# A change to a kernel

A Trainium2 kernel in Tile. Each change is traced through the code before it is run; then its result is given, and at the end why.

## The inputs

From the reference program:

~~~python
kernel_name = 'mk_cond_resid_d1_seqx_r2_c37050'
_drawn_inputs = setup_inputs
def setup_inputs(seed: int=0):
    np.random.seed(seed)
    _w = jnp.asarray
    def _rec_inputs():
        import jax
        import jax.numpy as jnp
        _rk = jax.random.key(seed)
        x = 7.22e-05 + 1 * jax.random.normal(jax.random.fold_in(_rk, 1), (8, 512, 1024), jnp.float32)
        _lenS = 512 - jax.random.randint(jax.random.fold_in(_rk, 7), (8,), 0, max(1, 512 // 4) + 1, jnp.int32)
        _lenS2 = 512 - jax.random.randint(jax.random.fold_in(_rk, 8), (8,), 0, max(1, 512 // 4) + 1, jnp.int32)
        cond_2048 = jax.random.bernoulli(jax.random.fold_in(_rk, 11), 0.5063, (8, 1024)).astype(jnp.float32)
        return (x, cond_2048)
    x, cond_2048 = _rec_inputs()
    def _L0_cond_setup():
        import jax, jax.numpy as jnp
        import numpy as np
        NH = 8
        NEG = -1e+30
        key = jax.random.key(seed)
        k1, k2, k3, k4 = jax.random.split(key, 4)
        B, D, T = (4, 512, 1024)
        x = jax.random.normal(k1, (B, D, T), dtype=jnp.float32)
        mask = jax.random.randint(k2, (B, T), 0, 2).astype(jnp.float32)
        lim = float(np.sqrt(6.0 / (D + D)))
        Wq = jax.random.uniform(k3, (D, D), dtype=jnp.float32, minval=-lim, maxval=lim)
        Wo = jax.random.uniform(k4, (D, D), dtype=jnp.float32, minval=-lim, maxval=lim)
        return {'x': x, 'mask': mask, 'Wq': Wq, 'Wo': Wo}
    _L0_cond_all = _L0_cond_setup()
    _L0_cond_in = {k: v for k, v in _L0_cond_all.items() if k in ('Wq', 'Wo')}
    del _L0_cond_all
    return {'x': x, 'cond_2048': cond_2048, 'L0_cond_Wq': _L0_cond_in['Wq'], 'L0_cond_Wo': _L0_cond_in['Wo']}
def setup_inputs(seed=0):
    import zlib
    import numpy as np
    out = dict(_drawn_inputs(seed))
    spreads = {}
    factors = {}
    for name, (base, spread) in spreads.items():
        noise = np.random.default_rng([zlib.crc32(name.encode()), seed]).standard_normal(out[name].shape)
        drawn = base * np.exp(spread * noise) if base else spread * noise
        out[name] = jnp.asarray(drawn.astype(out[name].dtype))
    for name, factor in factors.items():
        out[name] = (out[name] * factor).astype(out[name].dtype)
    return out
~~~

## The kernel

This version passes the check below.

~~~python
import math
from collections import deque
from contextlib import ExitStack
import concourse.bass as bass
import concourse.tile as tile
from concourse import mybir
from concourse.masks import make_identity
from concourse._compat import with_exitstack
F32 = mybir.dt.float32
AF = mybir.ActivationFunctionType
ALU = mybir.AluOpType
AX = mybir.AxisListType
PSUM = bass.MemoryType.PSUM
NH = 8
NEG = -1e30
@with_exitstack
def kernel_body(
    ctx: ExitStack,
    tc: tile.TileContext,
    x: bass.AP,
    mask: bass.AP,
    wq: bass.AP,
    wo: bass.AP,
    out: bass.AP,
):
    nc = tc.nc
    B, D, T = x.shape
    P = 128
    DK = D // NH
    SCALE = 1.0 / math.sqrt(DK)
    ND = D // P
    NT = T // P
    NB = 512
    NN = T // NB
    R = DK
    const = ctx.enter_context(tc.tile_pool(name="const", bufs=1))
    xp = ctx.enter_context(tc.tile_pool(name="xp", bufs=3))
    p2 = ctx.enter_context(tc.tile_pool(name="p2", bufs=2))
    p3 = ctx.enter_context(tc.tile_pool(name="p3", bufs=3))
    ps_s = ctx.enter_context(tc.tile_pool(name="ps_s", bufs=2, space=PSUM))
    ps_t = ctx.enter_context(tc.tile_pool(name="ps_t", bufs=3, space=PSUM))
    ps_v = ctx.enter_context(tc.tile_pool(name="ps_v", bufs=1, space=PSUM))
    ident = const.tile([P, P], F32, name="ident")
    make_identity(nc, ident)
    wqT = const.tile([P, ND, D], F32, name="wqT")
    woT = const.tile([P, ND, D], F32, name="woT")
    xs, masks, pens = {}, {}, {}
    def load_batch(b):
        xt = xp.tile([P, ND, T], F32, tag="x", name=f"x_{b}")
        for c in range(ND):
            nc.sync.dma_start(xt[:, c, :], x[b, c * P : (c + 1) * P, :])
        cb = p2.tile([P, T], F32, tag="cb", name=f"cb_{b}")
        nc.sync.dma_start(cb, mask[b].partition_broadcast(P))
        pen = p2.tile([P, T], F32, tag="pen", name=f"pen_{b}")
        nc.gpsimd.tensor_scalar(
            pen[R : R + 1, :], cb[R : R + 1, :], 1.0, -NEG, ALU.subtract, ALU.mult
        )
        xs[b], masks[b], pens[b] = xt, cb, pen
    def load_weights(w, wT, nm):
        wn = p2.tile([P, ND, D], F32, tag="wn", name=f"{nm}_n", bufs=1)
        nc.sync.dma_start(wn, w.rearrange("(c p) d -> p c d", p=P))
        for dc in range(ND):
            pt = ps_t.tile([P, NB], F32, tag="t", name=f"{nm}_t{dc}")
            for ec in range(ND):
                nc.tensor.transpose(
                    pt[:, ec * P : (ec + 1) * P], wn[:, ec, dc * P : (dc + 1) * P], ident
                )
            nc.any.tensor_copy(wT[:, dc, :], pt)
    pairs = {}
    def prep_tasks(b, pr):
        qT = p2.tile([P, T], F32, tag="qT", name=f"qT_{b}_{pr}")
        ka = p2.tile([R + 1, 2, T], F32, tag="ka", name=f"ka_{b}_{pr}")
        qa = p2.tile([R + 1, 2, T], F32, tag="qa", name=f"qa_{b}_{pr}")
        v = p2.tile([P, NT, P], F32, tag="v", name=f"v_{b}_{pr}")
        pairs[b, pr] = (ka, qa, v)
        cb, pen = masks[b], pens[b]
        def rows():
            for j in range(2):
                nc.gpsimd.tensor_copy(ka[R : R + 1, j, :], pen[R : R + 1, :])
                nc.gpsimd.tensor_copy(qa[R : R + 1, j, :], cb[R : R + 1, :])
        def project(n):
            cols = slice(n * NB, (n + 1) * NB)
            pq = ps_t.tile([P, NB], F32, tag="t", name=f"pq_{b}_{pr}_{n}")
            for dc in range(ND):
                nc.tensor.matmul(
                    pq,
                    wqT[:, dc, pr * P : (pr + 1) * P],
                    xs[b][:, dc, cols],
                    start=(dc == 0),
                    stop=(dc == ND - 1),
                )
            nc.scalar.copy(qT[:, cols], pq)
            for j in range(2):
                h = slice(j * DK, (j + 1) * DK)
                nc.vector.tensor_tensor(ka[0:DK, j, cols], qT[h, cols], cb[h, cols], ALU.mult)
            nc.gpsimd.tensor_scalar(qa[0:DK, :, cols], ka[0:DK, :, cols], SCALE, None, ALU.mult)
        def values(g):
            pv = ps_t.tile([P, NB], F32, tag="t", name=f"pv_{b}_{pr}_{g}")
            for i in range(NB // P):
                t = g * (NB // P) + i
                nc.tensor.transpose(pv[:, i * P : (i + 1) * P], qT[:, t * P : (t + 1) * P], ident)
            nc.vector.tensor_copy(
                v[:, g * (NB // P) : (g + 1) * (NB // P), :].rearrange("p a b -> p (a b)"), pv
            )
        tasks = [rows] + [lambda n=n: project(n) for n in range(NN)]
        return tasks + [lambda g=g: values(g) for g in range(NN)]
    def scores(u):
        b, pr, j, qc = u
        ka, qa, _ = pairs[b, pr]
        s = ps_s.tile([P, T], F32, tag="s", name="s_%d_%d_%d_%d" % u)
        for n in range(NN):
            nc.tensor.matmul(
                s[:, n * NB : (n + 1) * NB],
                qa[:, j, qc * P : (qc + 1) * P],
                ka[:, j, n * NB : (n + 1) * NB],
                start=True,
                stop=True,
            )
        nmax = p3.tile([P, 1], F32, tag="nmax", name="nmax_%d_%d_%d_%d" % u)
        nc.vector.tensor_reduce(nmax, s, AX.X, ALU.max, negate=True)
        if qc == 0:
            sums[b, pr, j] = p2.tile([P, NT], F32, tag="sum", name=f"sum_{b}_{pr}_{j}")
        e = p3.tile([P, T], F32, tag="e", name="e_%d_%d_%d_%d" % u)
        nc.scalar.activation(
            e, s, AF.Exp, bias=nmax, accum_out=sums[b, pr, j][:, qc : qc + 1]
        )
        es[u] = e
    def turn(u):
        e = es.pop(u)
        eT = p3.tile([P, NT, P], F32, tag="eT", name="eT_%d_%d_%d_%d" % u)
        for g in range(NN):
            pt = ps_t.tile([P, NB], F32, tag="t", name="pt_%d_%d_%d_%d_" % u + str(g))
            for i in range(NB // P):
                k = g * (NB // P) + i
                nc.tensor.transpose(pt[:, i * P : (i + 1) * P], e[:, k * P : (k + 1) * P], ident)
            dst = eT[:, g * (NB // P) : (g + 1) * (NB // P), :].rearrange("p a b -> p (a b)")
            if g == 0:
                nc.vector.tensor_copy(dst, pt)
            else:
                nc.scalar.copy(dst, pt)
        eTs[u] = eT
    def attend(u):
        b, pr, j, qc = u
        eT = eTs.pop(u)
        v = pairs[b, pr][2]
        if qc == 0:
            avs[b, pr, j] = ps_v.tile([P, NT, DK], F32, tag="av", name=f"av_{b}_{pr}_{j}")
        av = avs[b, pr, j]
        for k in range(NT):
            nc.tensor.matmul(
                av[:, qc, :],
                eT[:, k, :],
                v[:, k, j * DK : (j + 1) * DK],
                start=(k == 0),
                stop=(k == NT - 1),
            )
        if qc < NT - 1:
            return
        del avs[b, pr, j]
        rinv = p2.tile([P, NT], F32, tag="rinv", name=f"rinv_{b}_{pr}_{j}")
        nc.vector.reciprocal(rinv, sums.pop((b, pr, j)))
        if j == 0:
            cxs[b, pr] = p2.tile([P, NT, P], F32, tag="cx", name=f"cx_{b}_{pr}")
        cx = cxs[b, pr]
        nc.vector.tensor_tensor(
            cx[:, :, j * DK : (j + 1) * DK],
            av,
            rinv.unsqueeze(2).to_broadcast([P, NT, DK]),
            ALU.mult,
        )
        if j == 0:
            return
        del cxs[b, pr], pairs[b, pr]
        if pr == 0:
            cTs[b] = p2.tile([P, ND, T], F32, tag="cT", name=f"cT_{b}")
        extra.extend(lambda g=g: turn_context(b, pr, cx, g) for g in range(NN))
        if pr == ND - 1:
            extra.extend(lambda ec=ec, n=n: output(b, ec, n) for ec in range(ND) for n in range(NN))
    def turn_context(b, pr, cx, g):
        pc = ps_t.tile([P, NB], F32, tag="t", name=f"pc_{b}_{pr}_{g}")
        for i in range(NB // P):
            nc.tensor.transpose(pc[:, i * P : (i + 1) * P], cx[:, g * (NB // P) + i, :], ident)
        nc.vector.tensor_copy(cTs[b][:, pr, g * NB : (g + 1) * NB], pc)
    def output(b, ec, n):
        cols = slice(n * NB, (n + 1) * NB)
        po = ps_t.tile([P, NB], F32, tag="t", name=f"po_{b}_{ec}_{n}")
        for dc in range(ND):
            nc.tensor.matmul(
                po,
                woT[:, dc, ec * P : (ec + 1) * P],
                cTs[b][:, dc, cols],
                start=(dc == 0),
                stop=(dc == ND - 1),
            )
        o = p3.tile([P, NB], F32, tag="o", name=f"o_{b}_{ec}_{n}")
        nc.vector.tensor_tensor(o, po, xs[b][:, ec, cols], ALU.add)
        nc.gpsimd.dma_start(out[b, ec * P : (ec + 1) * P, cols], o)
    sums, es, eTs, avs, cxs, cTs = {}, {}, {}, {}, {}, {}
    extra = deque()
    order = [(b, pr) for b in range(B) for pr in range(ND)]
    load_weights(wq, wqT, "wq")
    load_batch(0)
    for task in prep_tasks(*order[0]):
        task()
    load_weights(wo, woT, "wo")
    units = [(b, pr, j, qc) for b, pr in order for j in range(2) for qc in range(NT)]
    for i in range(len(units) + 2):
        if i < len(units):
            b, pr, j, qc = units[i]
            if j == 0 and qc == 0:
                if pr == 0 and b + 1 < B:
                    load_batch(b + 1)
                nxt = order.index((b, pr)) + 1
                if nxt < len(order):
                    extra.extend(prep_tasks(*order[nxt]))
            scores(units[i])
        if 1 <= i <= len(units):
            turn(units[i - 1])
        if i >= 2:
            attend(units[i - 2])
        if extra:
            extra.popleft()()
    while extra:
        extra.popleft()()
_INS = ['x', 'cond_2048', 'L0_cond_Wq', 'L0_cond_Wo']
_OUTS = [((8, 512, 1024), 'float32')]
def kernel(**inputs):
    import numpy as _np
    import concourse.bacc as _bacc
    import concourse.tile as _tile
    from concourse import mybir as _mybir
    from concourse.bass_utils import run_bass_kernel_spmd as _run
    nc = _bacc.Bacc("TRN2", target_bir_lowering=False, num_devices=1)
    arrays, args = {}, []
    for name in _INS:
        a = _np.ascontiguousarray(inputs[name])
        arrays[f"in_{name}_dram"] = a
        args.append(nc.dram_tensor(f"in_{name}_dram", a.shape, _mybir.dt.from_np(a.dtype), kind="ExternalInput").ap())
    for i, (shape, dtype) in enumerate(_OUTS):
        dt = _mybir.dt.from_np(_np.dtype(dtype))
        args.append(nc.dram_tensor(f"out_{i}_dram", shape, dt, kind="ExternalOutput").ap())
    with _tile.TileContext(nc) as tc:
        kernel_body(tc, *args)
    r = _run(nc, [arrays], core_ids=[0])
    got = tuple(r.results[0][f"out_{i}_dram"] for i in range(len(_OUTS)))
    return got[0]
~~~

## The check

Each version is built for the chip and then run in the instruction-level simulator with its race detector on. The run must end, and the outputs must be finite and agree with the reference within bounds. A version can fail by a data race, a semaphore race, a deadlock, NaN or inf, wrong values, a read of memory that it has not written, or a refusal by the build. The simulator fills memory that was never written with NaN and refuses most reads of bytes that still belong to an earlier tile. Tile gives a tile its slot at its first write; tiles of one tag take their slots in the order in which the code first writes them, while other ready work may be reordered; a deadlock over slots is found when the kernel is built.

## Change 1, to the kernel above

~~~diff
--- before.py
+++ after.py
@@ -9,10 +9,11 @@
 F32 = mybir.dt.float32
 AF = mybir.ActivationFunctionType
 ALU = mybir.AluOpType
-AX = mybir.AxisListType
 PSUM = bass.MemoryType.PSUM
+DRAM = bass.MemoryType.DRAM
 NH = 8
 NEG = -1e30
+BIG = 3.0e38
 @with_exitstack
 def kernel_body(
     ctx: ExitStack,
@@ -32,196 +33,238 @@
     NT = T // P
     NB = 512
     NN = T // NB
-    R = DK
+    G = NB // P
     const = ctx.enter_context(tc.tile_pool(name="const", bufs=1))
-    xp = ctx.enter_context(tc.tile_pool(name="xp", bufs=3))
-    p2 = ctx.enter_context(tc.tile_pool(name="p2", bufs=2))
-    p3 = ctx.enter_context(tc.tile_pool(name="p3", bufs=3))
-    ps_s = ctx.enter_context(tc.tile_pool(name="ps_s", bufs=2, space=PSUM))
-    ps_t = ctx.enter_context(tc.tile_pool(name="ps_t", bufs=3, space=PSUM))
-    ps_v = ctx.enter_context(tc.tile_pool(name="ps_v", bufs=1, space=PSUM))
+    sb = ctx.enter_context(tc.tile_pool(name="sb", bufs=2))
+    ps = ctx.enter_context(tc.tile_pool(name="ps", bufs=2, space=PSUM))
+    dr = ctx.enter_context(tc.tile_pool(name="dr", bufs=2, space=DRAM))
     ident = const.tile([P, P], F32, name="ident")
     make_identity(nc, ident)
     wqT = const.tile([P, ND, D], F32, name="wqT")
     woT = const.tile([P, ND, D], F32, name="woT")
-    xs, masks, pens = {}, {}, {}
+    def bank(name):
+        return ps.tile([P, NB], F32, tag="t", name=name, bufs=3)
+    turns = [0]
+    def evict(dst, src):
+        turns[0] += 1
+        if turns[0] % 2:
+            nc.scalar.copy(dst, src)
+        else:
+            nc.vector.tensor_copy(dst, src)
+    xs, cqs, ncs, npens = {}, {}, {}, {}
     def load_batch(b):
-        xt = xp.tile([P, ND, T], F32, tag="x", name=f"x_{b}")
+        xs[b] = []
         for c in range(ND):
-            nc.sync.dma_start(xt[:, c, :], x[b, c * P : (c + 1) * P, :])
-        cb = p2.tile([P, T], F32, tag="cb", name=f"cb_{b}")
-        nc.sync.dma_start(cb, mask[b].partition_broadcast(P))
-        pen = p2.tile([P, T], F32, tag="pen", name=f"pen_{b}")
-        nc.gpsimd.tensor_scalar(
-            pen[R : R + 1, :], cb[R : R + 1, :], 1.0, -NEG, ALU.subtract, ALU.mult
-        )
-        xs[b], masks[b], pens[b] = xt, cb, pen
+            xt = sb.tile([P, T], F32, tag="x", name=f"x_{b}_{c}", bufs=2 * ND)
+            nc.sync.dma_start(xt, x[b, c * P : (c + 1) * P, :])
+            xs[b].append(xt)
+        cq = sb.tile([P, NT], F32, tag="cq", name=f"cq_{b}")
+        with nc.allow_non_contiguous_dma(reason="a column of the mask"):
+            nc.sync.dma_start(cq, mask[b].rearrange("(t p) -> p t", p=P))
+        n = sb.tile([P, T], F32, tag="nc", name=f"nc_{b}")
+        nc.sync.dma_start(n, mask[b].partition_broadcast(P))
+        npen = sb.tile([P, T], F32, tag="npen", name=f"npen_{b}")
+        nc.gpsimd.tensor_scalar(npen, n, -1.0, NEG, ALU.add, ALU.mult)
+        nc.gpsimd.tensor_scalar(n, n, -SCALE, None, ALU.mult)
+        cqs[b], ncs[b], npens[b] = cq, n, npen
     def load_weights(w, wT, nm):
-        wn = p2.tile([P, ND, D], F32, tag="wn", name=f"{nm}_n", bufs=1)
+        wn = sb.tile([P, ND, D], F32, tag="eT", name=f"{nm}_n")
         nc.sync.dma_start(wn, w.rearrange("(c p) d -> p c d", p=P))
         for dc in range(ND):
-            pt = ps_t.tile([P, NB], F32, tag="t", name=f"{nm}_t{dc}")
+            pt = bank(f"{nm}_t{dc}")
             for ec in range(ND):
                 nc.tensor.transpose(
                     pt[:, ec * P : (ec + 1) * P], wn[:, ec, dc * P : (dc + 1) * P], ident
                 )
-            nc.any.tensor_copy(wT[:, dc, :], pt)
+            evict(wT[:, dc, :], pt)
     pairs = {}
     def prep_tasks(b, pr):
-        qT = p2.tile([P, T], F32, tag="qT", name=f"qT_{b}_{pr}")
-        ka = p2.tile([R + 1, 2, T], F32, tag="ka", name=f"ka_{b}_{pr}")
-        qa = p2.tile([R + 1, 2, T], F32, tag="qa", name=f"qa_{b}_{pr}")
-        v = p2.tile([P, NT, P], F32, tag="v", name=f"v_{b}_{pr}")
-        pairs[b, pr] = (ka, qa, v)
-        cb, pen = masks[b], pens[b]
-        def rows():
-            for j in range(2):
-                nc.gpsimd.tensor_copy(ka[R : R + 1, j, :], pen[R : R + 1, :])
-                nc.gpsimd.tensor_copy(qa[R : R + 1, j, :], cb[R : R + 1, :])
-        def project(n):
+        qT = sb.tile([P, T], F32, tag="qT", name=f"qT_{b}_{pr}")
+        kT = sb.tile([P, T], F32, tag="kT", name=f"kT_{b}_{pr}")
+        v = sb.tile([P, NT, P], F32, tag="v", name=f"v_{b}_{pr}", bufs=3)
+        pairs[b, pr] = (qT, kT, v)
+        pq = {}
+        def project(n, dcs):
             cols = slice(n * NB, (n + 1) * NB)
-            pq = ps_t.tile([P, NB], F32, tag="t", name=f"pq_{b}_{pr}_{n}")
-            for dc in range(ND):
+            if dcs[0] == 0:
+                pq[n] = bank(f"pq_{b}_{pr}_{n}")
+            for dc in dcs:
                 nc.tensor.matmul(
-                    pq,
+                    pq[n],
                     wqT[:, dc, pr * P : (pr + 1) * P],
-                    xs[b][:, dc, cols],
+                    xs[b][dc][:, cols],
                     start=(dc == 0),
                     stop=(dc == ND - 1),
                 )
-            nc.scalar.copy(qT[:, cols], pq)
+            if dcs[-1] < ND - 1:
+                return
+            nc.vector.tensor_copy(qT[:, cols], pq.pop(n))
+            nc.gpsimd.tensor_tensor(kT[:, cols], qT[:, cols], ncs[b][:, cols], ALU.mult)
+        def values(g):
+            pv = bank(f"pv_{b}_{pr}_{g}")
+            for i in range(G):
+                t = g * G + i
+                nc.tensor.transpose(pv[:, i * P : (i + 1) * P], qT[:, t * P : (t + 1) * P], ident)
+            evict(v[:, g * G : (g + 1) * G, :].rearrange("p a b -> p (a b)"), pv)
+        tasks = [
+            lambda n=n, h=h: project(n, list(range(h * ND // 2, (h + 1) * ND // 2)))
+            for n in range(NN)
+            for h in range(2)
+        ]
+        return tasks + [lambda g=g: values(g) for g in range(NT // G)]
+    ss, ls, eTs, sums, avs, rbs, cTs = {}, {}, {}, {}, {}, {}, {}
+    def scores(u):
+        b, pr, qc = u
+        qT, kT, _ = pairs[b, pr]
+        nm = "%d_%d_%d" % u
+        s = [ps.tile([P, T], F32, tag="s", name=f"s_{nm}_{j}") for j in range(2)]
+        for n in range(NN):
             for j in range(2):
                 h = slice(j * DK, (j + 1) * DK)
-                nc.vector.tensor_tensor(ka[0:DK, j, cols], qT[h, cols], cb[h, cols], ALU.mult)
-            nc.gpsimd.tensor_scalar(qa[0:DK, :, cols], ka[0:DK, :, cols], SCALE, None, ALU.mult)
-        def values(g):
-            pv = ps_t.tile([P, NB], F32, tag="t", name=f"pv_{b}_{pr}_{g}")
-            for i in range(NB // P):
-                t = g * (NB // P) + i
-                nc.tensor.transpose(pv[:, i * P : (i + 1) * P], qT[:, t * P : (t + 1) * P], ident)
-            nc.vector.tensor_copy(
-                v[:, g * (NB // P) : (g + 1) * (NB // P), :].rearrange("p a b -> p (a b)"), pv
+                nc.tensor.matmul(
+                    s[j][:, n * NB : (n + 1) * NB],
+                    qT[h, qc * P : (qc + 1) * P],
+                    kT[h, n * NB : (n + 1) * NB],
+                    start=True,
+                    stop=True,
+                )
+        ss[u] = s
+        ls[u] = [None, None]
+        if qc % G == 0:
+            sums[b, pr, qc // G] = sb.tile([P, 2, G], F32, tag="sum", name=f"sum_{nm}", bufs=3)
+    def logits(u, j):
+        b, pr, qc = u
+        nm = "%d_%d_%d_%d" % (*u, j)
+        l = sb.tile([P, T], F32, tag="l", name=f"l_{nm}", bufs=4)
+        least = sb.tile([P, 1], F32, tag="least", name=f"least_{nm}", bufs=4)
+        nc.vector.tensor_tensor_reduce(
+            l, ss[u][j], npens[b], cqs[b][:, qc : qc + 1], BIG, ALU.add, ALU.min, least
+        )
+        ls[u][j] = (l, least)
+    def exponents(u, j):
+        b, pr, qc = u
+        l, least = ls[u][j]
+        acc = sums[b, pr, qc // G]
+        nc.scalar.activation(
+            l, l, AF.Exp, bias=least, scale=-1.0, accum_out=acc[:, j, qc % G : qc % G + 1]
+        )
+    def turn(u, j, g):
+        b, pr, qc = u
+        half = (b, pr, qc // G)
+        if half not in eTs:
+            eTs[half] = sb.tile([P, 2, NT, NB], F32, tag="eT", name="eT_%d_%d_%d" % half)
+        e = ls[u][j][0]
+        pt = bank("pt_%d_%d_%d_%d_%d" % (*u, j, g))
+        for i in range(G):
+            k = g * G + i
+            nc.tensor.transpose(pt[:, i * P : (i + 1) * P], e[:, k * P : (k + 1) * P], ident)
+        q = qc % G
+        evict(
+            eTs[half][:, j, g * G : (g + 1) * G, q * P : (q + 1) * P],
+            pt.rearrange("p (a b) -> p a b", a=G),
+        )
+    def shares(half):
+        b, pr, hf = half
+        nm = "%d_%d_%d" % half
+        acc = sums.pop(half)
+        pt = bank(f"pr_{nm}")
+        nc.tensor.transpose(pt[: 2 * G, :P], acc.rearrange("p a b -> p (a b)"), ident)
+        ri = sb.tile([2 * G, P], F32, tag="ri", name=f"ri_{nm}")
+        nc.vector.reciprocal(ri, pt[: 2 * G, :P])
+        row = dr.tile([2, NB], F32, tag="row", name=f"row_{nm}")
+        nc.sync.dma_start(row.rearrange("j (g p) -> (j g) p", p=P), ri)
+        rb = sb.tile([P, NB], F32, tag="rb", name=f"rb_{nm}")
+        for j in range(2):
+            nc.sync.dma_start(rb[j * DK : (j + 1) * DK, :], row[j].partition_broadcast(DK))
+        rbs[half] = rb
+    def attend(half, k):
+        b, pr, hf = half
+        nm = "%d_%d_%d" % half
+        v = pairs[b, pr][2]
+        if k == 0:
+            avs[half] = ps.tile([P, NB], F32, tag="av", name=f"av_{nm}", bufs=1)
+        av = avs[half]
+        for j in range(2):
+            h = slice(j * DK, (j + 1) * DK)
+            nc.tensor.matmul(
+                av[h, :], v[:, k, h], eTs[half][:, j, k, :], start=(k == 0), stop=(k == NT - 1)
             )
-        tasks = [rows] + [lambda n=n: project(n) for n in range(NN)]
-        return tasks + [lambda g=g: values(g) for g in range(NN)]
-    def scores(u):
-        b, pr, j, qc = u
-        ka, qa, _ = pairs[b, pr]
-        s = ps_s.tile([P, T], F32, tag="s", name="s_%d_%d_%d_%d" % u)
-        for n in range(NN):
-            nc.tensor.matmul(
-                s[:, n * NB : (n + 1) * NB],
-                qa[:, j, qc * P : (qc + 1) * P],
-                ka[:, j, n * NB : (n + 1) * NB],
-                start=True,
-                stop=True,
+        if k < NT - 1:
+            return
+        if hf == 0:
+            cTs[b, pr] = sb.tile([P, T], F32, tag="cT", name=f"cT_{b}_{pr}", bufs=ND + 2)
+        nc.vector.tensor_tensor(
+            cTs[b, pr][:, hf * NB : (hf + 1) * NB], av, rbs.pop(half), ALU.mult
+        )
+        del avs[half], eTs[half]
+        if hf == NN - 1 and pr == ND - 1:
+            extra.extend(
+                lambda ec=ec, n=n, h=h: output(b, ec, n, h)
+                for ec in range(ND)
+                for n in range(NN)
+                for h in range(2)
             )
-        nmax = p3.tile([P, 1], F32, tag="nmax", name="nmax_%d_%d_%d_%d" % u)
-        nc.vector.tensor_reduce(nmax, s, AX.X, ALU.max, negate=True)
-        if qc == 0:
-            sums[b, pr, j] = p2.tile([P, NT], F32, tag="sum", name=f"sum_{b}_{pr}_{j}")
-        e = p3.tile([P, T], F32, tag="e", name="e_%d_%d_%d_%d" % u)
-        nc.scalar.activation(
-            e, s, AF.Exp, bias=nmax, accum_out=sums[b, pr, j][:, qc : qc + 1]
-        )
-        es[u] = e
-    def turn(u):
-        e = es.pop(u)
-        eT = p3.tile([P, NT, P], F32, tag="eT", name="eT_%d_%d_%d_%d" % u)
-        for g in range(NN):
-            pt = ps_t.tile([P, NB], F32, tag="t", name="pt_%d_%d_%d_%d_" % u + str(g))
-            for i in range(NB // P):
-                k = g * (NB // P) + i
-                nc.tensor.transpose(pt[:, i * P : (i + 1) * P], e[:, k * P : (k + 1) * P], ident)
-            dst = eT[:, g * (NB // P) : (g + 1) * (NB // P), :].rearrange("p a b -> p (a b)")
-            if g == 0:
-                nc.vector.tensor_copy(dst, pt)
-            else:
-                nc.scalar.copy(dst, pt)
-        eTs[u] = eT
-    def attend(u):
-        b, pr, j, qc = u
-        eT = eTs.pop(u)
-        v = pairs[b, pr][2]
-        if qc == 0:
-            avs[b, pr, j] = ps_v.tile([P, NT, DK], F32, tag="av", name=f"av_{b}_{pr}_{j}")
-        av = avs[b, pr, j]
-        for k in range(NT):
-            nc.tensor.matmul(
-                av[:, qc, :],
-                eT[:, k, :],
-                v[:, k, j * DK : (j + 1) * DK],
-                start=(k == 0),
-                stop=(k == NT - 1),
-            )
-        if qc < NT - 1:
-            return
-        del avs[b, pr, j]
-        rinv = p2.tile([P, NT], F32, tag="rinv", name=f"rinv_{b}_{pr}_{j}")
-        nc.vector.reciprocal(rinv, sums.pop((b, pr, j)))
-        if j == 0:
-            cxs[b, pr] = p2.tile([P, NT, P], F32, tag="cx", name=f"cx_{b}_{pr}")
-        cx = cxs[b, pr]
-        nc.vector.tensor_tensor(
-            cx[:, :, j * DK : (j + 1) * DK],
-            av,
-            rinv.unsqueeze(2).to_broadcast([P, NT, DK]),
-            ALU.mult,
-        )
-        if j == 0:
-            return
-        del cxs[b, pr], pairs[b, pr]
-        if pr == 0:
-            cTs[b] = p2.tile([P, ND, T], F32, tag="cT", name=f"cT_{b}")
-        extra.extend(lambda g=g: turn_context(b, pr, cx, g) for g in range(NN))
-        if pr == ND - 1:
-            extra.extend(lambda ec=ec, n=n: output(b, ec, n) for ec in range(ND) for n in range(NN))
-    def turn_context(b, pr, cx, g):
-        pc = ps_t.tile([P, NB], F32, tag="t", name=f"pc_{b}_{pr}_{g}")
-        for i in range(NB // P):
-            nc.tensor.transpose(pc[:, i * P : (i + 1) * P], cx[:, g * (NB // P) + i, :], ident)
-        nc.vector.tensor_copy(cTs[b][:, pr, g * NB : (g + 1) * NB], pc)
-    def output(b, ec, n):
+    pos = {}
+    def output(b, ec, n, h):
         cols = slice(n * NB, (n + 1) * NB)
-        po = ps_t.tile([P, NB], F32, tag="t", name=f"po_{b}_{ec}_{n}")
-        for dc in range(ND):
+        if h == 0:
+            pos[b, ec, n] = bank(f"po_{b}_{ec}_{n}")
+        po = pos[b, ec, n]
+        for dc in range(h * ND // 2, (h + 1) * ND // 2):
             nc.tensor.matmul(
                 po,
                 woT[:, dc, ec * P : (ec + 1) * P],
-                cTs[b][:, dc, cols],
+                cTs[b, dc][:, cols],
                 start=(dc == 0),
                 stop=(dc == ND - 1),
             )
-        o = p3.tile([P, NB], F32, tag="o", name=f"o_{b}_{ec}_{n}")
-        nc.vector.tensor_tensor(o, po, xs[b][:, ec, cols], ALU.add)
+        if h == 0:
+            return
+        o = sb.tile([P, NB], F32, tag="o", name=f"o_{b}_{ec}_{n}", bufs=3)
+        nc.vector.tensor_tensor(o, po, xs[b][ec][:, cols], ALU.add)
         nc.gpsimd.dma_start(out[b, ec * P : (ec + 1) * P, cols], o)
-    sums, es, eTs, avs, cxs, cTs = {}, {}, {}, {}, {}, {}
     extra = deque()
     order = [(b, pr) for b in range(B) for pr in range(ND)]
-    load_weights(wq, wqT, "wq")
-    load_batch(0)
-    for task in prep_tasks(*order[0]):
-        task()
-    load_weights(wo, woT, "wo")
-    units = [(b, pr, j, qc) for b, pr in order for j in range(2) for qc in range(NT)]
-    for i in range(len(units) + 2):
-        if i < len(units):
-            b, pr, j, qc = units[i]
-            if j == 0 and qc == 0:
-                if pr == 0 and b + 1 < B:
-                    load_batch(b + 1)
-                nxt = order.index((b, pr)) + 1
-                if nxt < len(order):
-                    extra.extend(prep_tasks(*order[nxt]))
-            scores(units[i])
-        if 1 <= i <= len(units):
-            turn(units[i - 1])
-        if i >= 2:
-            attend(units[i - 2])
-        if extra:
+    units = [(b, pr, qc) for b, pr in order for qc in range(NT)]
+    with tc.manual_schedule():
+        load_weights(wq, wqT, "wq")
+        load_batch(0)
+        for task in prep_tasks(*order[0]):
+            task()
+        load_weights(wo, woT, "wo")
+        attending = deque()
+        for i in range(len(units) + 2 * G):
+            new = units[i] if i < len(units) else None
+            old = units[i - 1] if 1 <= i <= len(units) else None
+            if new:
+                b, pr, qc = new
+                if qc == 0:
+                    if pr == 1 and b + 1 < B:
+                        load_batch(b + 1)
+                    nxt = order.index((b, pr)) + 1
+                    if nxt < len(order):
+                        extra.extend(prep_tasks(*order[nxt]))
+                scores(new)
+            for t in range(4):
+                j, g = divmod(t, 2)
+                if old:
+                    turn(old, j, g)
+                if new and g == 0:
+                    logits(new, j)
+                if new and g == 1:
+                    exponents(new, j)
+                if t % 2 == 0 and attending:
+                    attend(*attending.popleft())
+                if t % 2 == 1 and extra:
+                    extra.popleft()()
+            if old and old[2] % G == G - 1:
+                half = (old[0], old[1], old[2] // G)
+                shares(half)
+                attending.extend((half, k) for k in range(NT))
+            if old:
+                del ls[old], ss[old]
+        while extra:
             extra.popleft()()
-    while extra:
-        extra.popleft()()
 _INS = ['x', 'cond_2048', 'L0_cond_Wq', 'L0_cond_Wo']
 _OUTS = [((8, 512, 1024), 'float32')]
 def kernel(**inputs):
~~~

### Trace

1. The diff, in order.
 - Constants: `AX` goes, `DRAM` and `BIG` arrive.
 - Pools: `sb` (2), `ps` (2), `dr` (2, DRAM). PSUM tags are `t` (3), `s` (2) and `av` (1).
 - `load_batch`: four `x` tiles per batch with `bufs=2 * ND`, plus `cq`, `nc`, `npen`; two gpsimd ops.
 - `load_weights`: its staging tile moves to tag `eT`; `evict` alternates ScalarE and VectorE.
 - `prep_tasks`: `qT`, `kT`, `v`; four half-projections and two `values`.
 - `scores`, `logits`, `exponents`, `turn`: K=64 matmuls, `tensor_tensor_reduce`, in-place Exp, `eT` per half.
 - `shares`: the sums go through a DRAM `row` and come back as `rb`. `attend` writes `av` transposed.
 - `output` is split in two halves. The main loop runs under `tc.manual_schedule()`, and `load_batch(b + 1)` moves to `pr == 1`.

2. Space. PSUM: `s` is 4 KiB x 2 = 4 banks, `t` 3, `av` 1, so 8 of 8.
 SBUF per partition: const 512+8192+8192 = 16896; `x` 32768; `nc` and `npen` 16384; `eT` 2 x 32768 = 65536; `qT` and `kT` 16384; `v` 12288; `l` 16384; `ri` 1024; `rb` 4096; `cT` 6 x 4096 = 24576; `o` 6144. That is 212480.
 The small tiles padded to 32 bytes are `cq` 64, `least` 128, `sum` 96, giving 212768. The Trainium skill gives about 208 KiB usable, 212992. It fits by a small margin.

3. Are the numbers right? `n` starts as c. `npen` is (c-1)·(-1e30), read before `n` is scaled in place by -SCALE, so `s` = -SCALE·c_k·q·k. With the argument order (scale, initial value, op0, op1), `l` = c_q·(s + npen) and `least` is its minimum. Exp of -l + least is the softmax numerator; a row with c_q = 0 gives all zeros and a uniform row, as before. The builder's handling of a `[P, 1]` scale is not shown. Only one input is in PSUM.

4. PSUM sharing. Does the second `start` in `av` clear the first group? j=0 writes partitions 0-63 and j=1 writes 64-127. The Trainium skill's PSUM page clears bits per bank and per written quadrant, so the groups are independent. The two K=64 row tiles of `scores` write separate `s` tiles in separate banks. Closed.

5. `shares`: `acc` [128, 8] transposes to [8, 128], row j·4+q. `row` flattens it to j, (g p), and the broadcast fills 64 partitions per j. The denominator matches the query columns of `av`. `row` is a pool tile, so its write and reads are tracked.

6. `eT` slots. Half 0 is turned at i=1..4 and its eight `attend` calls run at i=5..8, two per trip. Half 2, which takes half 0's slot, is first written at i=9. Closed. `rb` from the end of i=4 is used at i=8 and its slot is wanted again at the end of i=12; also closed.

7. The `extra` queue. A pair p starts at i=8p and its successor's six tasks are queued then, two popped per trip. For the last pair of a batch (p=3, b=0), unit 31 is turned at i=32, `attend` runs i=33..36, and k=7 comes at i=36, t=2. The six prep tasks queued at i=32 are gone by i=34. So sixteen `output` halves are queued at i=36: one popped at t=3, then two each at i=37, 38, 39. Seven are done before i=40.

8. At i=40, unit (1,1,0) starts: `if pr == 1 and b + 1 < B: load_batch(b + 1)` calls `load_batch(2)`. Tag `x` has 8 slots, held by batches 0 and 1, so `x_2_c` takes the slot of `x_0_c`. Have the readers of `x_0_c` been written yet? `output` reads them in `nc.vector.tensor_tensor(o, po, xs[b][ec][:, cols], ALU.add)`. Seven halves cover the adds ec0 n0, ec0 n1, ec1 n0. The adds ec1 n1, ec2 n0, ec2 n1, ec3 n0, ec3 n1 are still ahead, at i=40 to i=44 (the sixteenth half is at i=44, t=1). So the loads of `x_2_1`, `x_2_2`, `x_2_3` are written before the last reads of the tiles they replace.

9. Can per-engine queues still get through? First the sync queue: `shares` at the end of i=40 puts its `row` DMAs behind these loads. The multiply needing that `rb` is `attend` k=7 at i=44, t=2. The last add is at i=44, t=1, ahead of it on VectorE. That cycle does not close, by one slot of the inner loop.

10. Now the GpSimd queue. `load_batch(2)` also issues `nc.gpsimd.tensor_scalar(npen, n, -1.0, NEG, ALU.add, ALU.mult)`. It needs the DMA of `n`, which is on sync after all four `x_2_c` loads. So at i=40 GpSimd waits for `n_2`, and sync must first pass `x_2_3`, which waits for the adds ec3 n0 and ec3 n1.
 Behind that `tensor_scalar` on GpSimd stand the stores `nc.gpsimd.dma_start(out[b, ec * P : (ec + 1) * P, cols], o)` of ec1 n1 onward.
 Tag `o` has 3 slots. Adds 1-3 have their stores issued before i=40. Adds 4, 5, 6 (ec1 n1, ec2 n0, ec2 n1) take those slots. Add 7 (ec3 n0) needs the slot of add 4, whose store is queued behind the blocked `tensor_scalar`.

11. The ring: add ec3 n0 waits for the store of ec1 n1; that store waits behind `npen_2` on GpSimd; `npen_2` waits for the DMA of `n_2`; that DMA stands on sync behind the load of `x_2_3`; that load waits for the release of `x_0_3`, which needs add ec3 n0. The Trainium skill calls the GpSimd queue strict FIFO, and says a DMA's semaphore wait is made on the issuing sequencer before dispatch, so neither queue steps past its head.

12. Does reordering escape it? Without forced order the stores could be scheduled ahead of the `tensor_scalar`. `with tc.manual_schedule():` surrounds the whole loop, and its name says that the written order stands; its code is not shown. If the order is one global sequence, the load of `x_2_1` already asks for a slot whose last reader is later, which is an earlier block of the same kind. For b=0 the loads of batch 1 find fresh slots, so the first case is batch 2.

13. Remaining places. `cT` has six slots: outputs of batch 0 read `cT_0_*` until i=44. The fifth and sixth tiles, `cT_1_0` and `cT_1_1`, use the two spare slots; the seventh, `cT_1_2`, is first written near i=56. No fault. `v` with 3 slots and `qT`, `kT` with 2 are rewritten by the prep two pairs later, after their scores.

14. Weighing. Arithmetic, PSUM and space close, space by a small margin. The one fault is the slot cycle from `load_batch(2)` at i=40 through `x`, `n`, GpSimd and `o`. It holds on every schedule that keeps the written order per engine. The forecast is a deadlock over slots, likely reported at build; the uncertainty is what `manual_schedule` permits.

Verdict before the run: it deadlocks (chance of passing: 14 in 100).

### Result

The version deadlocked.

~~~text
DeadlockException: Deadlock detected!
Tile x_2_3_2122 (needed by I-2123, InstDMACopy from kernel.py::59) is waiting for a slot of tag 'x' of pool 'sb' (bufs=8); all of that tag's slots are held by x_0_3_107, x_1_0_506, x_1_1_508, x_1_2_510, x_1_3_512, x_2_0_2116, x_2_1_2118, x_2_2_2120.
Tile o_0_3_0_2324 (needed by I-2325, InstTensorTensor from kernel.py::224) is waiting for a slot of tag 'o' of pool 'sb' (bufs=3); all of that tag's slots are held by o_0_1_1_2161, o_0_2_0_2224, o_0_2_1_2274.
Tile s_1_1_4_1_2349 (needed by I-2351, InstMatmult from kernel.py::124) is waiting for a slot of tag 's' of pool 'ps' (bufs=2); all of that tag's slots are held by s_1_1_3_1_2299, s_1_1_4_0_2348.
If the tiles on a line above must be live at the same time, raise bufs= for their tag or give some of them another tag.
  line 285, in kernel: with _tile.TileContext(nc) as tc:
~~~

## Trying a fix

Steps 8, 10 and 11 found this fault: x_2_3 waits for x_0_3, whose reader add o_0_3_0 waits for the slot of o_0_1_1, stored behind npen_2 on GpSimd. The line s_1_1_4_1 is VectorE stalled behind that add. The repair loads after i=44.

~~~diff
--- before.py
+++ after.py
@@ -240,5 +240,5 @@
                 b, pr, qc = new
                 if qc == 0:
-                    if pr == 1 and b + 1 < B:
+                    if pr == 2 and b + 1 < B:
                         load_batch(b + 1)
                     nxt = order.index((b, pr)) + 1
~~~

The load of batch 2 moves to i=48. The sixteen output halves end at i=44, t=1, and the six queued prep tasks end at i=47, t=1, so every reader of x_0_c is written first. Prep of the next batch is queued only at i=56, still after its load. No tile grows, so the small margin of space stands. The remaining risk is a wrong value that the deadlock hid, such as the [P, 1] scale. Chance of passing: 82 in 100.

The patched version passed the check.

The run confirms that with the load at `pr == 2` the build finds an order, and that no wrong values lay behind the deadlock; it was not run on a chip. The patch cures the fault. It gives up eight trips of prefetch lead: batch b+1 is now loaded eight trips ahead of the trip that queues its first prep tasks. No other printed place needs mending.

## Why change 1 failed

The rule, from the code and the message: neither a load that reuses a slot, nor an instruction that waits for that load or for a transfer queued behind it, may stand, in an engine's kept order, ahead of work needed to release the slot. Here `npen_2` waits for `n_2`, which stands behind `x_2_3` on the sync queue. The original kernel had whole-batch `x` tiles with `bufs=3`, so `load_batch(b + 1)` reused the slot of batch b-2. The change left two batches of slots and loaded at `pr == 1`.

On a chip. The build stops while the instructions are being ordered, so no program exists and nothing reaches a chip.

The trace in hindsight. The forecast was right. Step 10 decided it, and step 11 closed the ring. Step 12 rested on the unseen `manual_schedule`. The result settles that doubt: `x_2_1` and `x_2_2` already hold slots, so the order is not the single global sequence that it allowed for. Step 13 is false where it says "`v` with 3 slots and `qT`, `kT` with 2 are rewritten by the prep two pairs later, after their scores": with `bufs=3`, `v` is rewritten three pairs later, and its last readers are the `attend` matmuls. Step 3 guessed the argument order of `tensor_tensor_reduce`; the passing patched version supports it.

To carry over. When a prefetch reuses slots under a kept per-engine order, count which reads of the old tiles are still unwritten at that trip. Then check whether the new load, a transfer queued behind it, or an instruction that waits for either sits on a queue ahead of work those reads need, such as the stores that free their output slots.
